# A change to a kernel

A Trainium2 kernel in raw Bass. Each change is traced through the code before it is run; then its result is given, and at the end why.

## The inputs

The reference program's inputs, by name, type and shape:

~~~text
x: float32 [3125, 256]
src: int32 [53125]
dst: int32 [53125]
edge_weight: float32 [53125]
L0_gnn_weight_l: float32 [256, 256]
L0_gnn_bias_l: float32 [256]
L0_gnn_weight_r: float32 [256, 256]
L0_gnn_bias_r: float32 [256]
L0_ffn_gate_w: float32 [256, 8]
L0_ffn_gate_b: float32 [8]
L0_ffn_w1: float32 [8, 256, 1024]
L0_ffn_b1: float32 [8, 1024]
L0_ffn_w2: float32 [8, 1024, 256]
L0_ffn_b2: float32 [8, 256]
~~~

## The kernel

This version passes the check below. Parts that the changes do not touch are left out, as marked.

~~~python
import concourse.bass as bass
from concourse import mybir
from contextlib import ExitStack
P = 128
N_NODES, D, F_HID, N_EXP = 3125, 256, 1024, 8
N_EDGES = 53125
KD = D // P
KF = F_HID // P
NB = -(-N_NODES // P)
LAST = N_NODES - (NB - 1) * P
EP = 125
EC = N_EDGES // EP
SC = 5
CC = EC // SC
UN = 5
NG = NB // UN
PIECE = CC // NG
HALVES = ((0, (PIECE + 1) // 2), ((PIECE + 1) // 2, PIECE))
CAP = 512
NJ = CAP // P
SHORT = -(-NJ * LAST // P)
SHIFT = (NJ - SHORT) * P
REC = 6
ROUNDS = -(-(EP * CC + SHIFT) // CAP)
LW = NB * REC
SLOTS = 489
# ... lines 27 to 39 stand in the diff
    ACT = mybir.ActivationFunctionType
    AX = mybir.AxisListType
    ctx = ExitStack()
    def sb(name, shape, dt):
        return ctx.enter_context(nc.sbuf_tensor(name, shape, dt))
# ... lines 45 to 52 left out
    def sem(name):
        return ctx.enter_context(nc.semaphore(name))
    with ctx:
        ident = sb("ident", [P, P], f32)
        before = sb("before", [EP, EP], bf16)
        upto = sb("upto", [P, P], bf16)
        ones = sb("ones", [P, P], bf16)
# ... lines 60 to 63 left out
        iota_i = sb("iota_i", [P, CAP], i32)
        iota_rank = sb("iota_rank", [P, CAP], f16)
        rev = sb("rev", [P, N_EXP], f32)
# ... lines 67 to 74 stand in the diff
        gb = sb("gb", [1, N_EXP], f32)
        b1_rows = sb("b1_rows", [N_EXP * KF, P], f32)
        b1_cols = sb("b1_cols", [P, N_EXP * KF], f32)
        b2_all = sb("b2_all", [P, N_EXP, D], f32)
# ... lines 79 to 86 left out
        acc = nodes[:, :].rearrange("p (n d) -> p n d", d=D)
        z_sb = nodes[:, 2 * KF * D:2 * KF * D + NT * D].rearrange("p (t d) -> p t d", d=D)
        early = region("early", 2 * NB * D)
        parts = {}
        def place(name, at, words, dt=f32):
            parts[name] = (at, at + words)
            assert at + words <= 2 * NB * D
            return early[:, at:at + words] if dt == f32 else placed(name, "early", at, words, dt)
# ... lines 95 to 101 stand in the diff
        odd = place("odd", parts["xnT"][1], 6 * D).bitcast(i32).rearrange("p (i t d) -> p i t d", i=3, t=2)
        stats = sb("stats", [P, UN, 6], f32)
        moments = sb("moments", [P, NB, 2], f32)
        rstd = sb("rstd", [P, NB, 1], f32)
        moments2 = sb("moments2", [P, UN, 2], f32)
        rstd2 = sb("rstd2", [P, UN, 1], f32)
        xn = sb("xn", [P, UN, D], f32)
        xt = sb("xt", [P, UN, D], f32)
        xr = xn
# ... lines 111 to 117 stand in the diff
        rank_top = sb("rank_top", [EP, 1], f32)
        rank_new = sb("rank_new", [1, 1], f32)
        rank_run = sb("rank_run", [1, 1], f32)
        rank_max = sb("rank_max", [1, 1], i32)
# ... lines 122 to 132 left out
        t_dst = sb("t_dst", [P, (SC + 1) * NB * NJ], u32)
        tmp_dst = sb("tmp_dst", [P, NJ, NB], f32)
        t_src = sb("t_src", [P, (SC + 1) * NB * NJ], f32)
# ... lines 136 to 150 stand in the diff
            return ps_sort[:, i, :] if i < 4 else bank[i - 4][:, :]
        HL = (4, 5, 6, 4, 5)
        AG = (4, 5, 6, 4, 5)
        TP = (0, 1, 2, 3, 0)
# ... lines 155 to 170 stand in the diff
        R = {n: sem("more_" + n) for n in ("rank_ready row_ready sort_used sort_done table_ready idx_ready hot_ready "
# ... lines 172 to 180 stand in the diff
            eng.sem_inc(S["passed"], 1)
        def record_rows(eng, s, g, c0, c1):
# ... lines 183 to 188 left out
        def more_rounds(eng, free, body):
            eng.wait_ge(S["max_ready"], SC)
            largest = eng.value_load(rank_max[0:1, 0:1], min_val=0, max_val=EP * CC + SHIFT)
            with eng.If(largest > CAP):
                eng.wait_ge(S["calm"], 1)
                for name, n in free:
                    eng.sem_inc(R[name], n)
# ... lines 196 to 204 left out
        def _(sp):
# ... lines 206 to 210 left out
            for rows, edge in ((e_src, src), (e_dst, dst), (e_w, edge_weight)):
                sp.dma_start(rows[:, :], edge.rearrange("(p c) -> p c", c=EC)).then_inc(S["edges_in"], 16)
            for g in range(1, NG):
                load_x(g)
            sp.wait_ge(S["consts2"], 1)
            sp.dma_start(acc[0:LAST, NB - 1, :], x[(NB - 1) * P:N_NODES, :]).then_inc(s_x[NG - 1], 16)
            for k in range(KD):
                sp.dma_start(wlr[:, k, D:2 * D], weight_r[k * P:(k + 1) * P, :]).then_inc(S["more_in"], 16)
            sp.dma_start(bias[:, 0, :], bias_l[None, :]).then_inc(S["more_in"], 16)
            sp.dma_start(bias[:, 1, :], bias_r[None, :]).then_inc(S["more_in"], 16)
            sp.dma_start(gw[:, :, :], gate_w.rearrange("(k p) e -> p k e", p=P)).then_inc(S["more_in"], 16)
            sp.dma_start(gb[:, :], gate_b[None, :]).then_inc(S["more_in"], 16)
            sp.dma_start(b1_rows[:, :], b1.rearrange("e (f p) -> (e f) p", p=P)).then_inc(S["more_in"], 16)
            with sp.Fori(0, NG) as g:
                sp.wait_ge(S["h_evac"], g * UN + 2 * UN)
                sp.dma_start(h_rows[bass.ds(g * (UN * P), UN * P), :].rearrange("(n p) d -> p n d", p=P),
                             h_sb[:, bass.ds(g * UN, UN), :]).then_inc(S["h_stored"], 16)
# ... lines 228 to 236 stand in the diff
            def load_w1(e):
                sp.dma_start(w1_raw.rearrange("p (k f) -> p k f", k=KD),
                             w1[bass.ds(e, 1)].rearrange("a (k p) f -> p (a k) f", p=P)).then_inc(S["w1_in"], 16)
            def load_w2(e):
                sp.dma_start(w2_raw.rearrange("p (f d) -> p f d", f=KF),
# ... lines 242 to 273 stand in the diff
            pool.memset(ident[:, :], 0.0)
            pool.memset(before[:, :], 1.0)
            pool.memset(upto[:, :], 1.0)
            pool.iota(iota_block[:, :], pattern=[[1, NB]], base=0, channel_multiplier=0,
                      allow_small_or_imprecise_dtypes=True)
            pool.iota(iota_node[:, :], pattern=[[1, P]], base=0, channel_multiplier=0,
                      allow_small_or_imprecise_dtypes=True)
# ... lines 281 to 286 stand in the diff
            pool.memset(ones_row[:, :], 1.0)
            pool.memset(run[:, :], 1.0)
            pool.memset(fills[:, 0, :], 0.0)
# ... lines 290 to 294 left out
            pool.affine_select(out=ident[:, :], in_=ident[:, :], compare_op=ALU.not_equal, fill=1.0,
                               base=0, pattern=[[-1, P]], channel_multiplier=1)
            pool.affine_select(out=before[:, :], in_=before[:, :], compare_op=ALU.is_gt, fill=0.0,
# ... lines 298 to 305 stand in the diff
            pool.tensor_copy(rec[:, :, 3], e_w[:, :])
            pool.drain()
            pool.tensor_tensor(w_rest, e_w[:, :], rec[:, :, 3], ALU.subtract)
# ... lines 309 to 313 left out
            def rows(g):
# ... lines 315 to 322 left out
            def gathers(Q, n, us=range(UN), short=False):
                for u in us:
                    after(pool, Q["idx_ready"], n * UN + (u + 1))
                    for j in range(SHORT if short and u == UN - 1 else NJ):
# ... lines 327 to 342 stand in the diff
                    gathers(S, g + s * NG)
                gathers(S, s * NG + (NG - 1), short=True)
            def more(s, k):
# ... lines 346 to 365 stand in the diff
                                   w1_parts[:, 0, :, :].rearrange("p k f -> p (k f)").bitcast(f32), ALU.subtract
                                   ).then_inc(S["w1_split"], 1)
            def split_w2(e, s):
                after(pool, S["w2_hi"], e + 1)
# ... lines 370 to 396 stand in the diff
                for s in range(2):
                    expert(2 * q + (1 + s), 1 - s)
# ... lines 399 to 404 stand in the diff
                act.dma_start(wlr[:, k, 0:D], weight_l[k * P:(k + 1) * P, :]).then_inc(S["w_in"], 16)
            act.sem_inc(S["xt_ready"], UN)
            act.sem_inc(S["h_evac"], UN)
# ... lines 408 to 411 left out
            for g in range(NG):
                for t in range(g * UN, (g + 1) * UN):
                    act.wait_ge(S["tp_ready"], UN + t + 1)
                    act.activation(xT[:, t, :], b(TP[t % UN])[:, 0:D], ACT.Copy).then_inc(S["xt_ready"], 1)
# ... lines 416 to 449 left out
            act.wait_ge(S["table_ready"], SC)
            for u in range(UN):
                copy_idx(S, (SC - 1) * NG, (SC - 1) * NG, u)
            def exponent(g):
                act.wait_ge(S["lmax_ready"], g + 1)
                act.activation(sm[:, 1, :, :], sm[:, 0, :, :], ACT.Exp).then_inc(S["exp_ready"], 1)
            def turned(g, u):
                act.wait_ge(S["tp2_ready"], g * UN + (u + 1))
# ... lines 458 to 478 stand in the diff
                act.wait_ge(S["hl_ready"], 8 * e + KF)
                act.activation(w1_parts[:, 0, :, :].rearrange("p k f -> p (k f)"), w1_raw, ACT.Copy
                               ).then_inc(S["w1_hi"], 1)
            def round_w2(e, s, again=True):
                act.wait_ge(S["w2_in"], 16 * e + 16)
                if again:
                    act.wait_ge(S["y_ready"], 2 * e - 2)
                act.activation(w2_parts[s][:, 0, :, :].rearrange("p f d -> p (f d)"), w2_raw, ACT.Copy
                               ).then_inc(S["w2_hi"], 1)
# ... lines 488 to 493 stand in the diff
                    act.wait_ge(S["tpe_ready"], 2 * e + (2 * KD + k + 1))
                    act.activation(xnT[:, 0, k, :], b(k), ACT.Copy).then_inc(S["xn_hi"], 1)
            def hidden(e):
                for f in range(KF):
                    act.wait_ge(S["hl_ready"], 8 * e + (KF + f + 1))
                    act.wait_ge(S["hid_split"], 8 * e + (f + 1))
                    bias_f = b1_cols[:, bass.ds(8 * e + f, 1)]
                    act.activation(hid[:, 0, f, 0:EVEN], b(UP[f])[:, 0:EVEN], ACT.Relu, bias=bias_f)
# ... lines 502 to 507 stand in the diff
                round_w2(e + 1, 1 - s, again)
            rows_hi(0)
            expert(0, 0, again=False)
# ... lines 511 to 515 left out
        def _(pe):
            pe.sem_inc(S["agg_done"], UN)
            pe.sem_inc(S["tp_ready"], UN)
            pe.sem_inc(S["hp_ready"], UN)
            pe.sem_inc(S["hl_ready"], KF)
            pe.sem_inc(S["tpe_ready"], 2 * KD)
            pe.sem_inc(S["sort_used"], 2)
            pe.sem_inc(S["lg_ready"], UN)
            pe.wait_ge(S["const"], 1)
            pe.wait_ge(S["w_in"], 16 * KD)
            def project(g):
                for u in range(UN):
# ... lines 528 to 530 left out
                    for k in range(KD):
                        last = pe.transpose(b(TP[u])[:, k * P:(k + 1) * P], xn[:, u, k * P:(k + 1) * P], ident[:, :])
                    last.then_inc(S["tp_ready"], 1)
                for u in range(UN):
# ... lines 535 to 537 left out
                    for k in range(KD):
                        last = pe.matmul(b(HL[u])[:, 0:D], lhsT=xT[:, t, k * P:(k + 1) * P],
                                         rhs=wlr[:, k, 0:D], start=(k == 0), stop=(k == KD - 1))
                    last.then_inc(S["hp_ready"], 1)
            def base(s):
# ... lines 543 to 549 left out
            def close_sort(Q):
                for j in range(NJ):
                    last = pe.matmul(ps_sort[:, j, 0:LW], lhsT=zero_bf[0:EP, 0:P], rhs=zero_bf[0:EP, 0:LW],
                                     start=False, stop=True)
                last.then_inc(Q["sort_done"], 1)
            def sort_piece(Q, m):
                for i, (c0, c1) in enumerate(HALVES):
                    pe.wait_ge(Q["row_ready"], 2 * m + (i + 1))
                    for c in range(c0, c1):
                        pe.wait_ge(Q["rank_ready"], m * PIECE + (c + 1))
                        for j in range(NJ):
                            last = pe.matmul(ps_sort[:, j, 0:LW], lhsT=at_rank[:, c, j * P:(j + 1) * P],
                                             rhs=at_blk[:, c, :], start=False, stop=False)
                    last.then_inc(Q["sort_used"], 1)
            def aggregate(Q, n, us=range(UN), own=False, at=None, short=False):
                for u in us:
# ... lines 566 to 581 left out
                    for j in range(tiles):
                        last = pe.matmul(b(AG[u])[:, 0:D], lhsT=hot[:, u * NJ + j, :],
# ... lines 584 to 629 left out
            def turn(g, d, u):
                pe.wait_ge(S["x2_ready"], g * UN + (u + 1))
# ... lines 632 to 638 stand in the diff
                for k in range(KD):
                    pe.matmul(LG[d][:, u, :], lhsT=xt[:, u, k * P:(k + 1) * P], rhs=gw[:, k, :],
# ... lines 641 to 660 stand in the diff
                        logits(g, d, u - 2)
# ... lines 662 to 684 stand in the diff
                pe.wait_ge(S["w1_split"], e + 1)
                pe.wait_ge(S["xn_split"], 2 * e + 4)
                for f in range(KF):
                    pe.wait_ge(S["relu_done"], 8 * e + used(UP, f))
                    for k in range(KD):
                        last = split_product(b(UP[f])[:, 0:EVEN], lambda i: w1_parts[:, i, k, f * P:(f + 1) * P],
                                             lambda i: xnT[:, i, k, 0:EVEN], k == 0, k == KD - 1)
                    last.then_inc(S["hl_ready"], 1)
            def down(e, s, h):
                pe.wait_ge(S["w2_split"], e + 1)
                pe.wait_ge(S["y_read"], 2 * e + (h + 1))
                for i in range(2):
                    t = 2 * h + i
                    for f in range(KF):
                        if t == 0:
                            pe.wait_ge(S["hid_split"], 8 * e + (f + 3))
                        last = split_product(b(DOWN[h])[:, i * D:(i + 1) * D],
# ... lines 702 to 704 left out
            def expert(e, s):
                up(e)
                turn_rows(e + 1, 1 - s)
                for h in range(2):
                    down(e, s, h)
# ... lines 710 to 718 left out
        def _(dve):
            dve.sem_inc(S["acc_added"], UN)
            dve.sem_inc(S["xt2_ready"], UN)
            dve.sem_inc(S["xn_split"], 2)
# ... lines 723 to 731 stand in the diff
            countT = count[:, :].rearrange("p (b c) -> p b c", c=CC)
            def block_hot(s):
                dve.tensor_tensor(blkT, blk[:, None, bass.ds(s * CC, CC)].broadcast_to([EP, NB, CC]),
# ... lines 735 to 836 left out
            for i, (data, op, by) in enumerate(((e_src, ALU.logical_shift_right, 7), (e_src, ALU.bitwise_and, 127),
                                                (e_dst, ALU.logical_shift_right, 4), (e_dst, ALU.bitwise_and, 15))):
                last = dve.tensor_scalar(e_bits[:, i, :], data[:, :], by, None, op)
            last.then_inc(S["bits_ready"], 1)
            normalize(0)
            spread(1)
# ... lines 843 to 848 stand in the diff
            block_hot(0)
            dve.sem_inc(S["block_ready"], 1)
# ... lines 851 to 882 left out
            def more(s, k):
# ... lines 884 to 899 left out
                dve.sem_inc(R["swept"], 1)
            more_rounds(dve, (("acc_added", UN),), more)
            dve.sem_inc(S["tail_ready"], 1)
            def smv(i):
                return sm[:, i, :, :]
# ... lines 905 to 918 stand in the diff
                dve.tensor_reduce(MAXL, LG[d], AX.X, ALU.max)
                dve.drain()
                dve.tensor_tensor(smv(0), LG[d], wide(MAXL), ALU.subtract).then_inc(S["lmax_ready"], 1)
# ... lines 922 to 932 stand in the diff
                dve.tensor_tensor(smv(3), smv(3), rev5, ALU.mult)
                dve.drain()
                dve.tensor_reduce(TOP, smv(3), AX.X, ALU.max)
# ... lines 936 to 1051 stand in the diff
_INS = ['x', 'src', 'dst', 'edge_weight', 'L0_gnn_weight_l', 'L0_gnn_bias_l', 'L0_gnn_weight_r', 'L0_gnn_bias_r',
        'L0_ffn_gate_w', 'L0_ffn_gate_b', 'L0_ffn_w1', 'L0_ffn_b1', 'L0_ffn_w2', 'L0_ffn_b2']
def kernel(**inputs):
# ... lines 1055 to 1059 left out
    arrays, args = {}, []
    for name in _INS:
        a = _np.ascontiguousarray(inputs[name])
# ... lines 1063 to 1070 stand in the diff
~~~

## The check

Each version is built for the chip and then run in the instruction-level simulator with its race detector on. The run must end, and the outputs must be finite and agree with the reference within bounds. A version can fail by a data race, a semaphore race, a deadlock, NaN or inf, wrong values, a read of memory that it has not written, or a refusal by the build. The simulator fills memory that was never written with NaN and refuses most reads of bytes that still belong to an earlier tile. The race detector takes semaphore waits and drains, with what follows from them, as order. Queue order serves between TensorE's matmuls and transposes, except in the row-tile case below; on another engine it does not order a compute instruction's write after an earlier compute instruction's read, whatever the distance. It also counts as data races, when nothing orders them, two engines on one PSUM bank and 32-partition quadrant, reads included; two matmuls from different row tiles of one tiling mode into one bank and quadrant; and two Pool instructions in which different Q7 cores both read or both write the same 16 partitions, the cores being counted from each operand's start partition. A wait on an engine's compute instruction covers its earlier compute instructions. Most reads of SBUF or PSUM bytes last written under another tensor's name are refused, padding included.

## Change 1, to the kernel above

~~~diff
--- before.py
+++ after.py
@@ -27,13 +27,14 @@
 EVEN = SLOTS + SLOTS % 2
 ROWS_E = 512
 NT = ROWS_E // P
-ROW = 2 * D + 2
+SEAT = 5
+SW = N_EXP * SEAT
 EPS = 1e-5
 FLT_MAX = 3.4028234663852886e38
 FAR = 65536.0
 assert EP * EC == N_EDGES and SC * CC == EC and NG * PIECE == CC and NG * UN == NB
 def graph_moe(nc, x, src, dst, edge_weight, weight_l, bias_l, weight_r, bias_r,
-              gate_w, gate_b, w1, b1, w2, b2, h_rows, dispatch, out):
+              gate_w, gate_b, w1, b1, w2, b2, h_rows, norm_rows, out):
     f32, f32r, bf16, f16 = mybir.dt.float32, mybir.dt.float32r, mybir.dt.bfloat16, mybir.dt.float16
     i32, u32 = mybir.dt.int32, mybir.dt.uint32
     ALU = mybir.AluOpType
@@ -67,8 +68,9 @@
         token1 = sb("token1", [P, NB], f32)
         valid = sb("valid", [P, NB], f32)
         fills = sb("fills", [P, 3, D], f32)
-        zero_row = sb("zero_row", [P, ROW], f32)
-        zero_bf = sb("zero_bf", [P, LW], bf16)
+        token_i = sb("token_i", [P, 3, NB], i32)
+        token_parts = sb("token_parts", [P, NB, 2], bf16)
+        zero_bf = sb("zero_bf", [P, max(LW, NT * SW)], bf16)
         wlr = sb("wlr", [P, KD, 2 * D], f32)
         bias = sb("bias", [1, 2, D], f32)
         gw = sb("gw", [P, KD, N_EXP], f32)
@@ -95,7 +97,9 @@
         xT = place("xT", 0, NB * D).rearrange("p (n d) -> p n d", d=D)
         h_sb = place("h", NB * D, NB * D).rearrange("p (n d) -> p n d", d=D)
         hot = place("hot", NB * D, UN * NJ * P).rearrange("p (n m) -> p n m", m=P)
-        drow = place("drow", 0, 2 * UN * ROW).rearrange("p (s u w) -> p s u w", s=2, w=ROW)
+        norm = place("norm", 0, 2 * UN * D).rearrange("p (s u d) -> p s u d", s=2, d=D)
+        at_place = place("at_place", parts["hot"][1], UN * ROWS_E // 2).bitcast(bf16).rearrange(
+            "p (u r) -> p u r", u=UN)
         full = place("full", 0, 2 * ROWS_E).rearrange("p (i t) -> p i t", i=2)
         hid = place("hid", parts["full"][1], 2 * KF * ROWS_E, f32r).rearrange("p (i f t) -> p i f t", i=2, f=KF)
         xnT = place("xnT", parts["hid"][1], 2 * KD * ROWS_E, f32r).rearrange("p (i k t) -> p i k t", i=2, k=KD)
@@ -111,7 +115,7 @@
         e_src = sb("e_src", [EP, EC], i32)
         e_dst = sb("e_dst", [EP, EC], i32)
         e_w = sb("e_w", [EP, EC], f32)
-        landed = sb("landed", [P, max(UN * NJ * D, 2 * NT * ROW)], f32)
+        landed = sb("landed", [P, UN * NJ * D], f32)
         fetched = landed[:, 0:UN * NJ * D].rearrange("p (n d) -> p n d", d=D)
         e_bits = landed[0:EP, 0:4 * EC].bitcast(i32).rearrange("p (i c) -> p i c", i=4)
         w_rest = landed[0:EP, 4 * EC:5 * EC]
@@ -136,15 +140,22 @@
         t_w = sb("t_w", [P, (SC + 1) * NB * NJ], f32)
         idx = sb("idx", [P, UN, NJ], u32)
         sm = sb("sm", [P, 8, UN, N_EXP], f32)
-        sc1 = sb("sc1", [P, 8, UN], f32)
+        sc1 = sb("sc1", [P, 5, UN], f32)
         hot_e = sb("hot_e", [P, UN, N_EXP], bf16)
         hot_sum = sb("hot_sum", [P, N_EXP], bf16)
         hot_new = sb("hot_new", [P, N_EXP], f32)
-        slot = sb("slot", [P, UN], u32)
-        xs_norm = landed[:, 0:2 * NT * D].rearrange("p (s t w) -> p s t w", s=2, t=NT)
-        xs = landed[:, 2 * NT * D:2 * NT * ROW].rearrange("p (s t w) -> p s t w", s=2, t=NT)
-        tok = sb("tok", [P, 2, NT], u32)
-        tok_f = sb("tok_f", [P, 2, NT], f32)
+        entry = sb("entry", [P, UN, SEAT], bf16)
+        entry_rest = sb("entry_rest", [P, UN], f32)
+        entries = sb("entries", [P, UN, SW], bf16)
+        seat_token = sb("seat_token", [P, N_EXP, NT], f32)
+        seat_tmp = sb("seat_tmp", [P, N_EXP, NT], f32)
+        seat_prob = sb("seat_prob", [P, N_EXP, NT], f32)
+        seat_from = sb("seat_from", [P, N_EXP, NT], u32)
+        seat_to = sb("seat_to", [P, N_EXP, NT], u32)
+        xs = landed[:, 0:2 * NT * D].rearrange("p (s t d) -> p s t d", s=2, t=NT)
+        row_from = sb("row_from", [P, 2, NT], u32)
+        row_to = sb("row_to", [P, 2, NT], u32)
+        prob = sb("prob", [P, 2, NT], f32)
         bank = [pb(f"bank{i}", [P, 512]) for i in range(4, 8)]
         ps_sort = pb("ps_sort", [P, 4, 512])
         def b(i):
@@ -155,16 +166,17 @@
         TP2 = (0, 1, 0, 1, 0)
         UP, DOWN = (2, 3, 6, 7, 2, 3, 6, 7), (4, 5)
         LG = [b(i)[:, 0:UN * N_EXP].rearrange("p (u e) -> p u e", e=N_EXP) for i in (2, 7)]
-        POS = b(3)[:, 0:UN * N_EXP].rearrange("p (u e) -> p u e", e=N_EXP)
+        POS = [b(i)[:, UN * N_EXP:2 * UN * N_EXP].rearrange("p (u e) -> p u e", e=N_EXP) for i in (2, 7)]
+        SEATS = b(3)[:, 0:NT * SW]
         def used(banks, u):
             n = len(banks)
             return next(v for v in range(n + u - 1, -1, -1) if banks[v % n] == banks[u]) + 1
         names = ("const passed consts2 edges_in w_in x_in bits_ready parts_ready wparts_ready total_ready base_ready "
                  "var_ready std_ready xn_ready tp_ready xt_ready hp_ready h_evac h_stored mom_ready calm block_ready row_ready xr_ready tail_ready "
                  "blk_ready rank_ready sort_used sort_done table_ready idx_ready hot_ready agg_done "
-                 "acc_added zeroed x2_ready x1_copied tp2_ready xt2_ready lg_ready lmax_ready exp_ready "
-                 "hote_ready pos_ready slot_ready drow_free dispatched x1_out "
-                 "xs_free tpe_ready xn_hi xn_split hl_ready relu_done hid_split y_ready y_read z_ready z_free w1_in w2_in w1_hi w2_hi w1_split w2_split more_in b2_in b1_t b1_ready "
+                 "acc_added x2_ready tp2_ready xt2_ready lg_ready lmax_ready exp_ready "
+                 "hote_ready pos_ready place_ready seat_done seats_ready from_ready row_from_ready x1_out "
+                 "tpe_ready xn_hi xn_split hl_ready relu_done hid_split y_ready y_read z_ready w1_in w2_in w1_hi w2_hi w1_split w2_split more_in b2_in b1_t b1_ready "
                  "top_ready top_t max_ready").split()
         S = {n: sem(n) for n in names}
         S["fetch"] = [sem(f"fetch{u}") for u in range(UN)]
@@ -172,9 +184,8 @@
                                            "agg_done acc_added swept").split()}
         R["fetch"] = [sem(f"more_fetch{u}") for u in range(UN)]
         s_x = [sem(f"x_in{g}") for g in range(NG)]
-        s_disp = [sem(f"disp{u}") for u in range(UN)]
-        s_norm = [sem(f"norm_in{i}") for i in range(2)]
         s_xs = [sem(f"xs_in{i}") for i in range(2)]
+        s_rows = [sem(f"rows_stored{i}") for i in range(2)]
         s_out = [sem(f"out_tile{t}") for t in range(NT)]
         def after(eng, semaphore, value):
             eng.wait_ge(semaphore, value)
@@ -228,9 +239,6 @@
             sp.dma_start(b2_all[:, :, :].rearrange("p e d -> p (e d)"),
                          b2.rearrange("e d -> (e d)")[None, :].broadcast_to([P, N_EXP * D])
                          ).then_inc(S["b2_in"], 16)
-            sp.wait_ge(S["zeroed"], 1)
-            sp.dma_start(dispatch.rearrange("(n p) w -> p n w", p=P),
-                         zero_row[:, None, :].broadcast_to([P, N_EXP * NT, ROW])).then_inc(S["dispatched"], 16)
             sp.wait_ge(S["table_ready"], SC)
             sp.wait_ge(S["max_ready"], SC)
             sp.wait_ge(S["tail_ready"], 1)
@@ -242,32 +250,19 @@
                              w2[bass.ds(e, 1)].rearrange("a (f p) d -> p (a f) d", p=P)).then_inc(S["w2_in"], 16)
             load_w1(0)
             load_w2(0)
+            for g in range(NG):
+                sp.wait_ge(S["x2_ready"], (g + 1) * UN)
+                sp.dma_start(norm_rows[g * UN * P:(g + 1) * UN * P, :].rearrange("(n p) d -> p n d", p=P),
+                             norm[:, g % 2, :, :]).then_inc(s_rows[g % 2], 16)
             sp.wait_ge(S["acc_added"], SC * NB + UN)
             sp.dma_start(out[0:(NB - 1) * P, :].rearrange("(n p) d -> p n d", p=P), acc[:, 0:NB - 1, :]
                          ).then_inc(S["x1_out"], 16)
             sp.dma_start(out[(NB - 1) * P:N_NODES, :], acc[0:LAST, NB - 1, :]).then_inc(S["x1_out"], 16)
-            def rows_of(e):
-                return dispatch[bass.ds(e * ROWS_E, ROWS_E), :].rearrange("(t p) w -> p t w", p=P)
-            def load_norm(e, s):
-                sp.wait_ge(S["tpe_ready"], 2 * e + 2)
-                sp.dma_start(xs_norm[:, s, :, :], rows_of(e)[:, :, 0:D]).then_inc(s_norm[s], 16)
-            def load_rest(e, s):
-                sp.wait_ge(S["xs_free"], e + 1)
-                sp.dma_start(xs[:, s, :, :], rows_of(e)[:, :, D:]).then_inc(s_xs[s], 16)
-            sp.wait_ge(S["drow_free"], NG + 2)
-            load_norm(0, 0)
-            load_rest(0, 0)
-            def following(e, s):
-                load_norm(e + 1, 1 - s)
+            with sp.Fori(0, N_EXP - 1) as e:
                 sp.wait_ge(S["w1_split"], e + 1)
                 load_w1(e + 1)
                 sp.wait_ge(S["w2_split"], e + 1)
                 load_w2(e + 1)
-                load_rest(e + 1, 1 - s)
-            following(0, 0)
-            with sp.Fori(0, (N_EXP - 2) // 2) as q:
-                for s in range(2):
-                    following(2 * q + (1 + s), 1 - s)
         @block.gpsimd
         def _(pool):
             pool.memset(acc[:, NB - 1, :], 0.0).then_inc(S["consts2"], 1)
@@ -281,6 +276,7 @@
             pool.iota(iota_i[:, :], pattern=[[1, CAP]], base=1, channel_multiplier=0)
             pool.iota(rev[:, :], pattern=[[-1, N_EXP]], base=N_EXP, channel_multiplier=0,
                       allow_small_or_imprecise_dtypes=True)
+            pool.iota(token_i[:, 0, :], pattern=[[P, NB]], base=1, channel_multiplier=1)
             pool.iota(token1[:, :], pattern=[[P, NB]], base=1, channel_multiplier=1,
                       allow_small_or_imprecise_dtypes=True)
             pool.memset(ones[:, :], 1.0)
@@ -298,8 +294,6 @@
                                base=0, pattern=[[1, EP]], channel_multiplier=-1)
             pool.affine_select(out=upto[:, :], in_=upto[:, :], compare_op=ALU.is_ge, fill=0.0,
                                base=0, pattern=[[1, P]], channel_multiplier=-1)
-            pool.drain()
-            pool.memset(zero_row[:, :], 0.0).then_inc(S["zeroed"], 1)
             pool.drain()
             pool.sem_inc(S["const"], 1)
             pool.wait_ge(S["edges_in"], 48)
@@ -327,16 +321,6 @@
                         pool.indirect_dma_start(
                             fetched[:, u * NJ + j, :], None, h_rows,
                             bass.IndirectOffsetOnAxis(ap=idx[:, u, j:j + 1], axis=0)).then_inc(Q["fetch"][u], 16)
-            def scatters(g, d):
-                for u in range(UN):
-                    after(pool, S["slot_ready"], g + 1)
-                    pool.indirect_dma_start(
-                        dispatch, bass.IndirectOffsetOnAxis(ap=slot[:, u:u + 1], axis=0), drow[:, d, u, :], None,
-                        bounds_check=N_EXP * ROWS_E - 1, oob_is_err=False).then_inc(s_disp[u], 16)
-            def scattered(g):
-                for u in range(UN):
-                    after(pool, s_disp[u], (g + 1) * 16)
-                pool.sem_inc(S["drow_free"], 1)
             pool.wait_ge(S["h_stored"], NG * 16)
             with pool.Fori(0, SC - 1) as s:
                 with pool.Fori(0, NG - 1) as g:
@@ -346,20 +330,9 @@
                 with pool.Fori(0, NG) as g:
                     gathers(R, k * NG + g)
             more_rounds(pool, (), more)
-            gathers(S, (SC - 1) * NG)
-            pool.wait_ge(S["dispatched"], 16)
-            def route(g, d, later=True):
-                gathers(S, g + (SC - 1) * NG, range(1, UN), short=not later)
-                scatters(g - 1, 1 - d)
-                if later:
-                    gathers(S, g + ((SC - 1) * NG + 1), range(0, 1))
-                scattered(g - 1)
-            gathers(S, (SC - 1) * NG + 1, range(0, 1))
-            with pool.Fori(0, (NG - 3) // 2) as q:
-                for i in range(2):
-                    route(2 * q + (1 + i), 1 - i)
-            route(NG - 2, 1)
-            route(NG - 1, 0, later=False)
+            with pool.Fori(0, NG - 1) as g:
+                gathers(S, g + (SC - 1) * NG)
+            gathers(S, SC * NG - 1, short=True)
             def split_w1(e):
                 after(pool, S["w1_hi"], e + 1)
                 pool.tensor_tensor(w1_parts[:, 1, :, :].rearrange("p k f -> p (k f)"), w1_raw,
@@ -370,27 +343,34 @@
                 pool.tensor_tensor(w2_parts[s][:, 1, :, :].rearrange("p f d -> p (f d)"), w2_raw,
                                    w2_parts[s][:, 0, :, :].rearrange("p f d -> p (f d)").bitcast(f32), ALU.subtract
                                    ).then_inc(S["w2_split"], 1)
+            def fetch_rows(e, s):
+                after(pool, S["row_from_ready"], e + 1)
+                after(pool, S["tpe_ready"], 2 * e + 2)
+                for t in range(NT):
+                    pool.indirect_dma_start(
+                        xs[:, s, t, :], None, norm_rows,
+                        bass.IndirectOffsetOnAxis(ap=row_from[:, s, t:t + 1], axis=0)).then_inc(s_xs[s], 16)
             split_w1(0)
             split_w2(0, 0)
-            scatters(NG - 1, 0)
-            scattered(NG - 1)
+            for i in range(2):
+                pool.wait_ge(s_rows[i], 16 * len(range(i, NG, 2)))
+            fetch_rows(0, 0)
             pool.wait_ge(S["x1_out"], 32)
             def send(e, s, h):
                 after(pool, S["z_ready"], 2 * e + (h + 1))
                 for t in (2 * h, 2 * h + 1):
                     rows = P if t < NT - 1 else SLOTS - (NT - 1) * P
                     pool.indirect_dma_start(
-                        out, bass.IndirectOffsetOnAxis(ap=tok[0:rows, s, t:t + 1], axis=0),
+                        out, bass.IndirectOffsetOnAxis(ap=row_to[0:rows, s, t:t + 1], axis=0),
                         z_sb[0:rows, t, :], None,
                         bounds_check=N_NODES - 1, oob_is_err=False, compute_op=ALU.add).then_inc(s_out[t], 16)
-                for t in (2 * h, 2 * h + 1):
-                    after(pool, s_out[t], 16 * e + 16)
-                pool.sem_inc(S["z_free"], 1)
             def expert(e, s):
                 send(e - 1, 1 - s, 0)
                 split_w1(e + 1)
                 send(e - 1, 1 - s, 1)
                 split_w2(e + 1, 1 - s)
+                fetch_rows(e + 1, 1 - s)
+            fetch_rows(1, 1)
             split_w1(1)
             split_w2(1, 1)
             with pool.Fori(0, (N_EXP - 2) // 2) as q:
@@ -399,6 +379,8 @@
             for e in range(N_EXP - 2, N_EXP):
                 for h in range(2):
                     send(e, e % 2, h)
+            for t in range(NT):
+                pool.wait_ge(s_out[t], 16 * N_EXP)
         @block.scalar
         def _(act):
             for k in range(KD):
@@ -458,21 +440,16 @@
                 act.wait_ge(S["lg_ready"], g * UN + (u + 1))
                 act.activation(xt[:, u, :], b(TP2[u])[:, 0:D], ACT.Copy).then_inc(S["xt2_ready"], 1)
             def route(g, d, later=True):
-                act.wait_ge(S["drow_free"], g + 1)
                 for u in range(UN):
                     if later:
                         copy_idx(S, g + ((SC - 1) * NG + 1), g + ((SC - 1) * NG + 1), u)
-                    act.wait_ge(S["acc_added"], g * UN + ((SC - 1) * NB + UN + u + 1))
-                    act.activation(drow[:, d, u, D:2 * D], acc[:, g * UN + u, :], ACT.Copy).then_inc(S["x1_copied"], 1)
                     if u > 0:
                         turned(g, u - 1)
                     root(g * UN + (NG + u), rstd2[:, u, :])
                 turned(g, UN - 1)
                 exponent(g)
-            route(0, 0)
-            with act.Fori(0, (NG - 3) // 2) as q:
-                for i in range(2):
-                    route(2 * q + (1 + i), 1 - i)
+            for g in range(NG - 2):
+                route(g, g % 2)
             route(NG - 2, 1)
             def round_w1(e):
                 act.wait_ge(S["w1_in"], 16 * e + 16)
@@ -488,6 +465,14 @@
             round_w1(0)
             round_w2(0, 0, again=False)
             route(NG - 1, 0, later=False)
+            def row_index(e, s, again=True):
+                if again:
+                    act.wait_ge(s_xs[s], 32 * (e - s))
+                act.activation(row_from[:, s, :], seat_from[:, bass.ds(e, 1), :], ACT.Copy
+                               ).then_inc(S["row_from_ready"], 1)
+            act.wait_ge(S["from_ready"], 1)
+            row_index(0, 0, again=False)
+            row_index(1, 1, again=False)
             act.wait_ge(S["x1_out"], 32)
             def rows_hi(e):
                 for k in range(KD):
@@ -502,6 +487,8 @@
                     act.activation(full[:, f % 2, 0:EVEN], b(UP[f])[:, 0:EVEN], ACT.Relu, bias=bias_f
                                    ).then_inc(S["relu_done"], 1)
             def expert(e, s, again=True):
+                if again:
+                    row_index(e + 1, 1 - s)
                 hidden(e)
                 round_w1(e + 1)
                 rows_hi(e + 1)
@@ -632,7 +619,7 @@
                 pe.wait_ge(S["xt2_ready"], g * UN + used(TP2, u))
                 for k in range(KD):
                     last = pe.transpose(b(TP2[u])[:, k * P:(k + 1) * P],
-                                        drow[:, d, u, k * P:(k + 1) * P], ident[:, :])
+                                        norm[:, d, u, k * P:(k + 1) * P], ident[:, :])
                 last.then_inc(S["tp2_ready"], 1)
             def logits(g, d, u):
                 pe.wait_ge(S["xt2_ready"], g * UN + (UN + u + 1))
@@ -641,20 +628,31 @@
                               start=(k == 0), stop=False)
                 pe.matmul(LG[d][:, u, :], lhsT=ones_row[:, :], rhs=gb[:, :], start=False, stop=True
                           ).then_inc(S["lg_ready"], 1)
-            def position(g):
+            def position(g, d):
                 pe.wait_ge(S["hote_ready"], g + 1)
                 for u in range(UN):
-                    pe.matmul(POS[:, u, :], lhsT=ones[:, :], rhs=hot_sum[:, :], start=True, stop=False)
+                    pe.matmul(POS[d][:, u, :], lhsT=ones[:, :], rhs=hot_sum[:, :], start=True, stop=False)
                     for v in range(u):
-                        pe.matmul(POS[:, u, :], lhsT=ones[:, :], rhs=hot_e[:, v, :], start=False, stop=False)
-                    last = pe.matmul(POS[:, u, :], lhsT=upto[:, :], rhs=hot_e[:, u, :], start=False, stop=True)
+                        pe.matmul(POS[d][:, u, :], lhsT=ones[:, :], rhs=hot_e[:, v, :], start=False, stop=False)
+                    last = pe.matmul(POS[d][:, u, :], lhsT=upto[:, :], rhs=hot_e[:, u, :], start=False, stop=True)
                 last.then_inc(S["pos_ready"], 1)
+            def seats(g):
+                pe.wait_ge(S["place_ready"], g + 1)
+                for u in range(UN):
+                    for j in range(NT):
+                        last = pe.matmul(SEATS[:, j * SW:(j + 1) * SW], lhsT=at_place[:, u, j * P:(j + 1) * P],
+                                         rhs=entries[:, u, :], start=False, stop=False)
+                last.then_inc(S["seat_done"], 1)
+            def no_seats(start, stop):
+                return pe.matmul(SEATS, lhsT=zero_bf[:, 0:P], rhs=zero_bf[:, 0:NT * SW], start=start, stop=stop)
             def route(g, d, before=True, short=False):
                 n = g + (SC - 1) * NG
                 for u in range(UN):
                     aggregate(S, n, (u,), at=(SC - 1, g), short=short)
                     if u == 0 and before:
-                        position(g - 1)
+                        position(g - 1, 1 - d)
+                    if u == 1 and before:
+                        seats(g - 1)
                     if u > 0:
                         turn(g, d, u - 1)
                     if u > 1:
@@ -662,23 +660,22 @@
                 logits(g, d, UN - 2)
                 turn(g, d, UN - 1)
                 logits(g, d, UN - 1)
-            route(0, 0, before=False)
-            with pe.Fori(0, (NG - 3) // 2) as q:
-                for i in range(2):
-                    route(2 * q + (1 + i), 1 - i)
-            route(NG - 2, 1)
-            route(NG - 1, 0, short=True)
-            position(NG - 1)
+            no_seats(True, False)
+            for g in range(NG):
+                route(g, g % 2, before=(g > 0), short=(g == NG - 1))
+            position(NG - 1, 0)
+            seats(NG - 1)
+            no_seats(False, True).then_inc(S["seats_ready"], 1)
             def split_product(outp, left, right, first, last):
                 pe.matmul(outp, lhsT=left(0), rhs=right(0), start=first, stop=False)
                 pe.matmul(outp, lhsT=left(0), rhs=right(1), start=False, stop=False)
                 return pe.matmul(outp, lhsT=left(1), rhs=right(0), start=False, stop=last)
             def turn_rows(e, s):
-                pe.wait_ge(s_norm[s], 8 * (e - s) + 16)
+                pe.wait_ge(s_xs[s], 32 * (e - s) + 64)
                 pe.wait_ge(S["xn_split"], 2 * e + 2)
                 for k in range(KD):
                     for t in range(NT):
-                        last = pe.transpose(b(k)[:, t * P:(t + 1) * P], xs_norm[:, s, t, k * P:(k + 1) * P],
+                        last = pe.transpose(b(k)[:, t * P:(t + 1) * P], xs[:, s, t, k * P:(k + 1) * P],
                                             ident[:, :])
                     last.then_inc(S["tpe_ready"], 1)
             def up(e):
@@ -723,9 +720,6 @@
             dve.sem_inc(S["relu_done"], KF)
             dve.sem_inc(S["hid_split"], 2)
             dve.sem_inc(S["y_read"], 2)
-            dve.sem_inc(S["xs_free"], 2)
-            dve.sem_inc(S["z_free"], 2)
-            dve.sem_inc(S["drow_free"], 2)
             dve.memset(zero_bf[:, :], 0.0)
             dve.memset(rank_run[:, :], 0.0)
             blkT = in_blk[:, :].rearrange("p (b c) -> p b c", c=CC)
@@ -843,6 +837,10 @@
             dve.wait_ge(S["const"], 1)
             dve.tensor_copy(iota_rank[:, :], iota_i[:, :])
             dve.tensor_scalar(valid[:, :], token1[:, :], float(N_NODES), None, ALU.is_le)
+            dve.tensor_scalar(token_i[:, 1, :], token_i[:, 0, :], 4, None, ALU.logical_shift_right)
+            dve.tensor_scalar(token_i[:, 2, :], token_i[:, 0, :], 15, None, ALU.bitwise_and)
+            dve.drain()
+            dve.tensor_copy(token_parts[:, :, :].rearrange("p n i -> p i n"), token_i[:, 1:3, :])
             normalize(1)
             spread(2)
             dve.wait_ge(S["parts_ready"], 1)
@@ -905,14 +903,14 @@
             def wide(ap):
                 return ap[:, :, None].broadcast_to([P, UN, N_EXP])
             rev5 = rev[:, None, :].broadcast_to([P, UN, N_EXP])
-            MAXL, SUM, RCP, PRB, TOP, PLACE, OVER, AT = (sc1[:, i, :] for i in range(8))
+            MAXL, SUM, PRB, TOP, PLACE = (sc1[:, i, :] for i in range(5))
             def block(g, d, u, later):
                 n = g + (SC - 1) * NG
                 add_and_next(n, g, (u,), later)
                 dve.drain()
                 moment([acc[:, g * UN + u, :]], moments2[:, u:u + 1, :], rstd2[:, u:u + 1, :])
                 invert(g * UN + (NG + u), rstd2[:, u, :])
-                dve.tensor_scalar(drow[:, d, u, 0:D], acc[:, g * UN + u, :], moments2[:, u, 0:1],
+                dve.tensor_scalar(norm[:, d, u, :], acc[:, g * UN + u, :], moments2[:, u, 0:1],
                                   rstd2[:, u, :], ALU.subtract, ALU.mult).then_inc(S["x2_ready"], 1)
             def choose(g, d):
                 dve.wait_ge(S["lg_ready"], g * UN + 2 * UN)
@@ -922,11 +920,9 @@
                 dve.wait_ge(S["exp_ready"], g + 1)
                 dve.tensor_reduce(SUM, smv(1), AX.X, ALU.add)
                 dve.drain()
-                dve.reciprocal(RCP, SUM)
-                dve.drain()
-                dve.tensor_tensor(smv(2), smv(1), wide(RCP), ALU.mult)
-                dve.drain()
-                dve.tensor_reduce(PRB, smv(2), AX.X, ALU.max)
+                dve.reciprocal(PRB, SUM)
+                dve.drain()
+                dve.tensor_tensor(smv(2), smv(1), wide(PRB), ALU.mult)
                 dve.drain()
                 dve.tensor_tensor(smv(3), smv(2), wide(PRB), ALU.is_equal)
                 dve.drain()
@@ -936,116 +932,133 @@
                 dve.drain()
                 dve.tensor_tensor(smv(4), rev5, wide(TOP), ALU.is_equal)
                 dve.drain()
-                dve.tensor_tensor(smv(4), smv(4), wide(valid[:, bass.ds(g * UN, UN)]), ALU.mult)
-                dve.drain()
-                dve.tensor_copy(hot_e[:, :, :], smv(4)).then_inc(S["hote_ready"], 1)
+                dve.tensor_tensor(hot_e[:, :, :], smv(4), wide(valid[:, g * UN:(g + 1) * UN]), ALU.mult
+                                  ).then_inc(S["hote_ready"], 1)
             def queue(g, d):
+                dve.drain()
+                dve.tensor_copy(entry[:, :, 0:2], token_parts[:, g * UN:(g + 1) * UN, :])
+                dve.tensor_copy(entry[:, :, 2], PRB)
+                dve.drain()
+                dve.tensor_tensor(entry_rest[:, :], PRB, entry[:, :, 2], ALU.subtract)
+                dve.drain()
+                dve.tensor_copy(entry[:, :, 3], entry_rest[:, :])
+                dve.drain()
+                dve.tensor_tensor(entry[:, :, 4], entry_rest[:, :], entry[:, :, 3], ALU.subtract)
                 dve.wait_ge(S["pos_ready"], g + 1)
-                dve.tensor_tensor(smv(5), POS, smv(4), ALU.mult)
-                dve.tensor_reduce(hot_new[:, :], smv(4).rearrange("p u e -> p e u"), AX.X, ALU.add)
+                dve.tensor_tensor(smv(5), POS[d], hot_e[:, :, :], ALU.mult)
+                dve.tensor_reduce(hot_new[:, :], hot_e[:, :, :].rearrange("p u e -> p e u"), AX.X, ALU.add)
                 dve.drain()
                 dve.tensor_tensor(hot_sum[:, :], hot_sum[:, :], hot_new[:, :], ALU.add)
                 dve.tensor_reduce(PLACE, smv(5), AX.X, ALU.add)
-                dve.tensor_scalar(AT, TOP, -float(ROWS_E), float(N_EXP * ROWS_E - 1), ALU.mult, ALU.add)
-                dve.drain()
-                dve.tensor_tensor(AT, AT, PLACE, ALU.add)
-                dve.tensor_scalar(OVER, PLACE, float(SLOTS), FAR, ALU.is_gt, ALU.mult)
-                dve.tensor_scalar(SUM, PLACE, 0.5, FAR, ALU.is_lt, ALU.mult)
-                dve.drain()
-                dve.tensor_tensor(AT, AT, OVER, ALU.add)
-                dve.tensor_copy(drow[:, d, :, 2 * D], PRB)
-                dve.tensor_copy(drow[:, d, :, 2 * D + 1], token1[:, bass.ds(g * UN, UN)])
-                dve.drain()
-                after(dve, S["drow_free"], g + 2)
-                dve.tensor_tensor(slot[:, :], AT, SUM, ALU.add)
-                dve.drain()
-                dve.wait_ge(S["x1_copied"], g * UN + UN)
-                dve.sem_inc(S["slot_ready"], 1)
+                if g > 0:
+                    dve.wait_ge(S["seat_done"], g)
+                dve.tensor_tensor(entries[:, :, :].rearrange("p u (e i) -> p u e i", i=SEAT),
+                                  hot_e[:, :, :, None].broadcast_to([P, UN, N_EXP, SEAT]),
+                                  entry[:, :, None, :].broadcast_to([P, UN, N_EXP, SEAT]), ALU.mult)
+                dve.drain()
+                for u in range(UN):
+                    last = dve.tensor_scalar(at_place[:, u, :], iota_rank[:, 0:ROWS_E], PLACE[:, u:u + 1], None,
+                                             ALU.is_equal)
+                last.then_inc(S["place_ready"], 1)
             def route(g, d, before=True, later=True):
                 if before:
                     choose(g - 1, 1 - d)
                     queue(g - 1, 1 - d)
-                after(dve, S["drow_free"], g + 1)
+                if g > 1:
+                    dve.wait_ge(s_rows[d], 16 * (g // 2))
                 for u in range(UN):
                     block(g, d, u, later)
-            route(0, 0, before=False)
-            with dve.Fori(0, (NG - 3) // 2) as q:
-                for i in range(2):
-                    route(2 * q + (1 + i), 1 - i)
-            route(NG - 2, 1)
-            route(NG - 1, 0, later=False)
+            for g in range(NG):
+                route(g, g % 2, before=(g > 0), later=(g < NG - 1))
             choose(NG - 1, 0)
             queue(NG - 1, 0)
+            def seat(i):
+                return SEATS.rearrange("p (t e i) -> p e t i", e=N_EXP, i=SEAT)[:, :, :, i]
+            dve.wait_ge(S["seats_ready"], 1)
+            dve.tensor_scalar(seat_tmp[:, :, :], seat(0), 16.0, None, ALU.mult)
+            dve.drain()
+            dve.tensor_tensor(seat_token[:, :, :], seat_tmp[:, :, :], seat(1), ALU.add)
+            dve.drain()
+            dve.tensor_scalar(seat_from[:, :, :], seat_token[:, :, :], -1.0, 0.0, ALU.add, ALU.max
+                              ).then_inc(S["from_ready"], 1)
+            dve.tensor_scalar(seat_tmp[:, :, :], seat_token[:, :, :], 0.5, FAR, ALU.is_lt, ALU.mult)
+            dve.tensor_copy(seat_prob[:, :, :], seat(2))
+            dve.drain()
+            dve.scalar_tensor_tensor(out=seat_to[:, :, :], in0=seat_tmp[:, :, :], scalar=-1.0,
+                                     in1=seat_token[:, :, :], op0=ALU.add, op1=ALU.add)
+            for i in (3, 4):
+                dve.tensor_tensor(seat_prob[:, :, :], seat_prob[:, :, :], seat(i), ALU.add)
+                dve.drain()
             dve.wait_ge(S["b2_in"], 16)
-            dve.wait_ge(S["drow_free"], NG + 2)
+            for i in range(2):
+                dve.wait_ge(s_rows[i], 16 * len(range(i, NG, 2)))
             dve.wait_ge(S["x1_out"], 32)
             for i in range(2):
-                dve.tensor_copy(hid[:, i, :, EVEN:], fills[:, 0, None, EVEN - ROWS_E:].broadcast_to([P, KF, ROWS_E - EVEN]))
+                dve.tensor_copy(hid[:, i, :, EVEN:],
+                                fills[:, 0, None, EVEN - ROWS_E:].broadcast_to([P, KF, ROWS_E - EVEN]))
             dve.drain()
+            STEPS = 7
             def rows_rest(e):
                 for k in range(KD):
                     dve.wait_ge(S["xn_hi"], 2 * e + (k + 1))
                     dve.tensor_tensor(xnT[:, 1, k, :], b(k), xnT[:, 0, k, :].bitcast(f32), ALU.subtract
                                       ).then_inc(S["xn_split"], 1)
             def tokens(e, s):
-                dve.wait_ge(s_xs[s], 8 * (e - s) + 16)
-                dve.tensor_scalar(tok_f[:, s, :], xs[:, s, :, D + 1], 0.5, FAR, ALU.is_lt, ALU.mult)
-                dve.drain()
-                dve.scalar_tensor_tensor(out=tok_f[:, s, :], in0=tok_f[:, s, :], scalar=-1.0,
-                                         in1=xs[:, s, :, D + 1], op0=ALU.add, op1=ALU.add)
-                dve.drain()
-                dve.tensor_copy(tok[:, s, :], tok_f[:, s, :])
-            def output(e, s, h, step):
+                dve.tensor_copy(row_to[:, s, :], seat_to[:, bass.ds(e, 1), :])
+                dve.tensor_copy(prob[:, s, :], seat_prob[:, bass.ds(e, 1), :])
+                dve.drain()
+            def output(e, s, h, step, again=True):
                 z = z_sb[:, 2 * h:2 * h + 2, :]
                 if step == 0:
-                    dve.wait_ge(S["z_free"], 2 * e + (h + 1))
+                    if again:
+                        for t in (2 * h, 2 * h + 1):
+                            dve.wait_ge(s_out[t], 16 * e)
                     dve.wait_ge(S["y_ready"], 2 * e + (h + 1))
                     dve.tensor_tensor(z, b(DOWN[h])[:, :].rearrange("p (t d) -> p t d", d=D),
                                       b2_all[:, bass.ds(e, 1), :].broadcast_to([P, 2, D]), ALU.add
                                       ).then_inc(S["y_read"], 1)
                 elif step == 1:
                     for t in range(2 * h, 2 * h + 2):
-                        dve.tensor_scalar(z_sb[:, t, :], z_sb[:, t, :], xs[:, s, t, D:D + 1], None, ALU.mult)
+                        dve.tensor_scalar(z_sb[:, t, :], z_sb[:, t, :], prob[:, s, t:t + 1], None, ALU.mult)
                 elif step == 2:
                     dve.tensor_tensor(odd[:, 0, :, :], z, z, ALU.not_equal)
                 elif step == 3:
                     dve.tensor_scalar(odd[:, 1, :, :], z, FLT_MAX, None, ALU.is_gt)
                     dve.tensor_scalar(odd[:, 2, :, :], z, -FLT_MAX, None, ALU.is_lt)
-                elif step < 7:
+                else:
                     i = step - 4
-                    dve.copy_predicated(z, odd[:, i, :, :], fills[:, i, None, :].broadcast_to([P, 2, D]))
-                else:
-                    dve.tensor_scalar(z, z, 1.0, None, ALU.mult).then_inc(S["z_ready"], 1)
-            def hidden_rest(e, s, before=True):
+                    last = dve.copy_predicated(z, odd[:, i, :, :], fills[:, i, None, :].broadcast_to([P, 2, D]))
+                    if i == 2:
+                        last.then_inc(S["z_ready"], 1)
+            def hidden_rest(e, s, before=True, again=True):
                 if before:
-                    output(e - 1, 1 - s, 1, 0)
+                    output(e - 1, 1 - s, 1, 0, again)
                 for f in range(KF):
                     dve.wait_ge(S["relu_done"], 8 * e + (KF + f + 1))
                     dve.tensor_tensor(hid[:, 1, f, 0:EVEN], full[:, f % 2, 0:EVEN],
                                       hid[:, 0, f, 0:EVEN].bitcast(f32), ALU.subtract).then_inc(S["hid_split"], 1)
-                    if before and f < KF - 1:
+                    if before and f + 1 < STEPS:
                         dve.drain()
                         output(e - 1, 1 - s, 1, f + 1)
-                if before:
+            def first_tiles(e, s, again=True):
+                tokens(e, s)
+                for step in range(STEPS):
+                    output(e, s, 0, step, again)
                     dve.drain()
-                    dve.sem_inc(S["xs_free"], 1)
-            def first_tiles(e, s):
-                tokens(e, s)
-                for step in range(8):
-                    output(e, s, 0, step)
-                    dve.drain()
-            def expert(e, s):
+            def expert(e, s, again=True):
                 rows_rest(e)
-                first_tiles(e - 1, 1 - s)
-                hidden_rest(e, s)
+                first_tiles(e - 1, 1 - s, again)
+                hidden_rest(e, s, again=again)
             rows_rest(0)
             hidden_rest(0, 0, before=False)
-            with dve.Fori(0, (N_EXP - 2) // 2) as q:
+            expert(1, 1, again=False)
+            expert(2, 0)
+            with dve.Fori(1, (N_EXP - 2) // 2) as q:
                 for s in range(2):
                     expert(2 * q + (1 + s), 1 - s)
             expert(N_EXP - 1, 1)
             first_tiles(N_EXP - 1, 1)
-            for step in range(8):
+            for step in range(STEPS):
                 output(N_EXP - 1, 1, 1, step)
                 dve.drain()
     return nc
@@ -1063,8 +1076,8 @@
         arrays[f"in_{name}_dram"] = a
         args.append(nc.dram_tensor(f"in_{name}_dram", a.shape, _mybir.dt.from_np(a.dtype), kind="ExternalInput").ap())
     h_rows = nc.dram_tensor("h_rows", (NB * P, D), _mybir.dt.float32, kind="Internal").ap()
-    dispatch = nc.dram_tensor("dispatch", (N_EXP * ROWS_E, ROW), _mybir.dt.float32, kind="Internal").ap()
+    norm_rows = nc.dram_tensor("norm_rows", (NB * P, D), _mybir.dt.float32, kind="Internal").ap()
     out = nc.dram_tensor("out_0_dram", (N_NODES, D), _mybir.dt.float32, kind="ExternalOutput").ap()
-    graph_moe(nc, *args, h_rows, dispatch, out)
+    graph_moe(nc, *args, h_rows, norm_rows, out)
     r = _run(nc, [arrays], core_ids=[0])
     return r.results[0]["out_0_dram"]
~~~

### Trace

1. The hunks in order.
- Constants and signature: `ROW` goes, `SEAT = 5` and `SW = 40` come; DRAM `dispatch` becomes `norm_rows`.
- SBUF: `zero_row` goes; `token_i`, `token_parts` come; `zero_bf` widens to 160 columns.
- `early`: `drow` becomes `norm` (words 0 to 2560); `at_place` is added behind `hot`.
- `landed` shrinks to 5120 words; `entry`, `entries`, the `seat_*` tensors, `row_from`, `row_to`, `prob` come; `xs` takes words 0 to 2048.
- PSUM: `POS` moves into banks 2 and 7, `SEATS` takes bank 3.
- Semaphores: `drow_free`, `xs_free`, `z_free`, `slot_ready`, `s_disp`, `s_norm` and others go; `place_ready`, `seat_done`, `seats_ready`, `from_ready`, `row_from_ready`, `s_rows` come.
- SP: stores `norm` and no longer loads expert rows. Its loop only loads weights.
- Pool: scatters go; `fetch_rows` gathers expert rows; `send` no longer waits for its output.
- ACT: the x1 copy goes, `row_index` comes.
- PE: `position` alternates banks, `seats` and `no_seats` come, `turn_rows` waits on `s_xs`.
- DVE: seat entries, new index arithmetic, seven output steps, direct `s_out` waits.
- Kernel wrapper: `norm_rows` of shape (3200, 256).

2. Placement. `xT` ends at word 6400 and `hot` at 6400 + 5·4·128 = 8960. `at_place` takes 5·512/2 = 1280 words, ending at 10240, under 12800. `full` is 0 to 1024, `hid` to 9216, `xnT` to 11264, `odd` to 12800. `at_place` therefore meets `hid` and `xnT`. Could these overwrite it while `seats` reads? DVE's `hid` fill comes after `dve.wait_ge(S["seats_ready"], 1)`. ACT's `xnT` copy waits for `tpe_ready`, raised by PE transposes behind all the seat matmuls. Closed.

3. `norm` double buffering. For g=2, DVE waits `s_rows[0] >= 16`, which is group 0's store; for g=3 `s_rows[1] >= 16`; for g=4 `s_rows[0] >= 32`. PE's earlier transposes of the slot lie before the `lg_ready` that `choose(g - 1, ...)` awaits. The final counts are 48 and 32, equal to `16 * len(range(i, NG, 2))`. Closed.

4. Seats. `SEATS` is 4·40 = 160 columns, inside one 512-column bank. `no_seats(True, False)` starts the group and clears the bits; later matmuls use `start=False`. By the Trainium skill's PSUM page, the first such matmul accumulates over whatever the start wrote, here zeros. Nothing else starts a group in bank 3 during routing, because `POS` has left it. `entries` is rewritten for g>0 after `seat_done >= g`. Closed for accumulation.

5. Does `no_seats(True, False)` overwrite bank 3 while DVE still reads the last sort table from `ps_sort`? The old first write to bank 3 in routing followed `hote_ready`; the new one has no wait of its own. PE's preceding lines and DVE's table reads are in left-out ranges. `more_rounds` awaits `max_ready`, whose producer is not printed. This stays possible but undecided.

6. Values. A token splits as 16·(t>>4) + (t&15), with parts at most 200 and 15, exact in bf16. An empty seat gives `seat_from` = max(-1, 0) = 0 and `seat_to` = 65536 − 1, beyond `N_NODES - 1`, so nothing is written. A full seat gives token−1 for both. An invalid token has `hot_e` zero, hence place 0, and matches no rank from 1 to 512. `PRB` = 1/sum is the largest softmax value, since the largest exponential is 1. Closed.

7. `row_to` reuse. `tokens(2, 0)` writes slot 0 in DVE `expert(3, 1)`. Before it, `output(1, 1, h, 0)` waited `s_out[t] >= 16` for all four tiles, so expert 0's sends have landed. `z_sb` is protected by the same waits. Closed.

8. Fetch counts. Each fetch adds 4·16 = 64. `turn_rows` waits `32 * (e - s) + 64`: 64 for e=0, 64 for e=1 (s=1), 128 for e=2. `tpe_ready` starts at 4 and gains 2 per expert, so `fetch_rows(2, 0)` needs 6, the end of `turn_rows(0)`. The counts agree. The order on the queues is still open.

9. First expert by hand. Pool issues `fetch_rows(0, 0)`, then `fetch_rows(1, 1)`, then `split_w1(1)`, `split_w2(1, 1)`. ACT `expert(0)` runs `hidden(0)`, `round_w1(1)`, `rows_hi(1)`, `round_w2(1, ...)`. `rows_hi(1)` needs `turn_rows(1, 1)`, which needs `fetch_rows(1, 1)`. That fetch stands in front of `split_w2(1, 1)`, and `row_index(1, 1, again=False)` was issued early. It proceeds, and `w2_hi` reaches 2.

10. Next trip, e=1. Pool runs
`send(e - 1, 1 - s, 0)`, `split_w1(e + 1)`, `send(e - 1, 1 - s, 1)`, `split_w2(e + 1, 1 - s)`, `fetch_rows(e + 1, 1 - s)`.
So `fetch_rows(2, 0)` is behind `split_w2(2, 0)`, whose first line is `after(pool, S["w2_hi"], e + 1)`, here `w2_hi >= 3`. Increments come only from `round_w2`: expert 0 gave the first, expert 1 the second. The third is `round_w2(2, 0)` in ACT `expert(1)`.

11. ACT `expert(1)` is `row_index(2, 0)`, `hidden(1)`, `round_w1(2)`, `rows_hi(2)`, then `round_w2(e + 1, 1 - s, again)`. `rows_hi(2)` waits `tpe_ready >= 2*2 + (4 + 0 + 1) = 9`. After `turn_rows(1)` the value is 4 + 4 = 8. The ninth comes from `turn_rows(2, 0)`, at whose head PE waits `s_xs[0] >= 128`. Only 64 have arrived, from `fetch_rows(0, 0)`; the rest is `fetch_rows(2, 0)`.

12. Can another path break the ring? SP no longer loads any expert rows. No other code increments `s_xs`. An early extra `w2_hi` in an unseen line would make the first `split_w2` wait meaningless, and nothing printed has one; the pre-increments of `tpe_ready` (2·KD) are already counted. The sends ahead of the split complete: they need DVE output of expert 0, which `hidden(1)` and `up(1)` feed. The old code put `load_norm(e + 1, ...)` on SP in front of the `w2_split` wait, so its row fetch did not depend on the split. Here Pool waits for ACT's `round_w2(2)`, ACT for PE's `turn_rows(2)`, and PE for Pool's `fetch_rows(2)`. The ring is closed.

13. Weighing. The ring of steps 10 to 12 holds on every schedule, for any data, at the second expert. The open question of step 5 is only possible and rests on unprinted lines; it would be met earlier if real. The forecast is a hang, with Pool, ACT and PE standing on `w2_hi`, `tpe_ready` and `s_xs[0]`.

Verdict before the run: it deadlocks (chance of passing: 4 in 100).

### Result

The version deadlocked.

~~~text
DeadlockException: Deadlock detected!
simulate(): machine quiescent with 10 timeline(s) still parked — deadlock:
  Core 0: PE waits for PL, PL waits for ACT, ACT waits for PE.
  The program has branches, so an instruction said to be still to come may never run.
  Core 0: PE is stuck at I-8635 (FusedRegOps, just before kernel.py:678): xs_in0 (Sem195) is 64 and must be >= 128. PL I-803 (DMACopy, kernel.py:350) would add 16, but comes 6 instructions after I-789, where PL is stuck; 3 more instructions would add to it.
  Core 0: PL is stuck at I-789 (EventSemaphore, just before kernel.py:343): w2_hi (Sem160) is 2 and must be >= 3. ACT I-1691 (Activation, kernel.py:463) would add 1, but comes 4 instructions after I-1682, where ACT is stuck; 1 more instruction would add to it.
  Core 0: ACT is stuck at I-1682 (Activation, kernel.py:480): tpe_ready (Sem148) is 8 and must be >= 9. PE I-4838 (Matmult, kernel.py:678) would add 1, but comes 4 instructions after I-8635, where PE is stuck; 3 more instructions would add to it.
  Core 0: SP is stuck at I-134 (DMACopy, kernel.py:249): w2_split (Sem162) is 2 and must be >= 3. PL I-790 (TensorTensor, kernel.py:
~~~

## Trying a fix

Steps 10 to 12 found this ring. PE holds at `xs_in0` 64 of 128, Pool at `w2_hi` 2 of 3, and ACT at `tpe_ready` 8 of 9. The cure is to issue `fetch_rows(e + 1, 1 - s)` ahead of the splits.

~~~diff
--- before.py
+++ after.py
@@ -366,9 +366,9 @@
                         bounds_check=N_NODES - 1, oob_is_err=False, compute_op=ALU.add).then_inc(s_out[t], 16)
             def expert(e, s):
+                fetch_rows(e + 1, 1 - s)
                 send(e - 1, 1 - s, 0)
                 split_w1(e + 1)
                 send(e - 1, 1 - s, 1)
                 split_w2(e + 1, 1 - s)
-                fetch_rows(e + 1, 1 - s)
             fetch_rows(1, 1)
             split_w1(1)
~~~

At the head of `expert(1, 1)`, `fetch_rows(2, 0)` needs `row_from_ready` 3, raised by ACT's `row_index(2, 0)`, and `tpe_ready` 6, raised by `turn_rows(0, 0)`. Neither needs a later Pool instruction, and `s_xs[0]` then reaches 128. The same holds at every expert. The slot and index reuse waits stay. The remaining risk is a race hidden so far, most likely among the output sends that no longer wait for each other. Chance of passing: 85 in 100.

The patched version passed the check.

The run confirms that the simulator's check passes with the fetch first; the patched version was not run on a chip. The patch cures the fault: it moves one call, adds no wait and gives up nothing of the change. `fetch_rows(1, 1)` already stands ahead of its splits, so no other printed place needs mending. The race that the forecast feared among the output sends was not reported.

## Why change 1 failed

The deciding rule comes from the code: each engine passes its own waits in program order, so a load queued behind a wait cannot supply what that wait needs through other engines. Before the change `load_norm(e + 1, 1 - s)` stood on SP ahead of both split waits of its trip, and Pool issued no fetch of expert rows. A chip would be harmed too (not run): the Trainium skill's page on debugging hangs names unsatisfiable semaphore waits as a cause.

The trace in hindsight. Steps 10 to 12 decided it, and they hold. One detail of step 1 is false and does not touch the verdict: `landed` does not shrink, because the old `max(UN * NJ * D, 2 * NT * ROW)` is max(5120, 4112) = 5120 words, the same as the new size.

Step 5 rested on left-out lines: whether DVE's last sort-table reads of bank 3 are ordered before `no_seats(True, False)`. The patched version keeps that line and passes the race detector, so in the simulator the doubt is closed; the ordering lines remain unprinted. Step 12's doubt about an unseen extra `w2_hi` is settled by the message, which gives 2.

To carry over. When a load moves to another engine, or to a later place in the same engine's loop, follow one steady trip through every wait placed ahead of it on that engine, and check that none needs, through the other engines, the data this load brings.
